# A change to a kernel

A Trainium2 kernel in raw Bass. Each change is traced through the code before it is run; then its result is given, and at the end why.

## The inputs

The reference program's inputs, by name, type and shape:

~~~text
L0_attn_x: float32 [4, 512, 128]
L0_attn_Wq: float32 [128, 128]
L0_attn_Wk: float32 [128, 128]
L0_attn_Wv: float32 [128, 128]
L0_attn_Wg: float32 [128, 128]
L0_attn_Wgk1: float32 [128, 16]
L0_attn_Wgk2: float32 [16, 128]
L0_attn_bgk2: float32 [128]
L0_attn_gamma: float32 [128]
L0_attn_beta: float32 [128]
L0_attn_Wout: float32 [128, 128]
L0_ffn_w1_w: float32 [512, 128]
L0_ffn_w1_s: float32 [512]
L0_ffn_w2_w: float32 [512, 128]
L0_ffn_w2_s: float32 [512]
L0_ffn_h1_w: float32 [512, 512]
L0_ffn_h1_s: float32 [512]
L0_ffn_h2_w: float32 [512, 512]
L0_ffn_h2_s: float32 [512]
L0_ffn_w3_w: float32 [128, 512]
L0_ffn_w3_s: float32 [128]
~~~

## The kernel

This version passes the check below. Parts that the changes do not touch are left out, as marked.

~~~python
from contextlib import ExitStack
import concourse.bass as bass
from concourse import mybir
P = 128
F32 = mybir.dt.float32
F32R = mybir.dt.float32r
ALU = mybir.AluOpType
ACT = mybir.ActivationFunctionType
EPS = 1e-5
GATE_SCALE = 1.0 / 16.0
SILU_SET, GELU_SET = "silu_and_others", "gelu_and_others"
def gla_ffn_kernel(nc, x, Wq, Wk, Wv, Wg, Wgk1, Wgk2, bgk2, gamma, beta, Wout,
                   w1_w, w1_s, w2_w, w2_s, h1_w, h1_s, h2_w, h2_s, w3_w, w3_s, out):
    B, L, HID = x.shape
    RANK = Wgk1.shape[1]
    D_HID = w1_w.shape[0]
    HEADS = 16
    DH = HID // HEADS
    TILES = L // P
    OB = D_HID // P
    assert HID == P and L == 512 and DH == 8 and OB == 4
    with ExitStack() as ctx:
        def sb(name, shape, dt=F32):
            return ctx.enter_context(nc.sbuf_tensor(name, shape, dt))
        def sem(name):
            return ctx.enter_context(nc.semaphore(name))
        def arena(name, nbytes, *tensors):
            base = -(-nc.sbuf_base // 32) * 32
            slab = sb(name, [P, nbytes // 4])
            return [nc.alloc_sbuf_tensor_at(n, shape, dt, offset=base + off) for n, shape, dt, off in tensors]
        ROW = L * 4
        x_hi, x_lo, f1_hi, f1_lo, lo_abs = arena(
            "place_f1", 2 * B * ROW, ("x_hi", [P, B, L], F32R, 0), ("x_lo", [P, B, L], F32R, B * ROW),
            ("f1_hi", [P, OB, L], F32R, 0), ("f1_lo", [P, OB, L], F32R, OB * ROW),
            ("lo_abs", [P, 2 * D_HID], F32, 2 * ROW))
# ... lines 36 to 38 left out
        w12_raw, w3_raw, out_tok = arena(
            "place_out", B * ROW, ("w12_raw", [P, 2, OB, HID], F32, 0), ("w3_raw", [P, D_HID], F32, 2 * ROW),
            ("out_tok", [P, B, TILES, HID], F32, 0))
        rep_f, ones_f, y = arena(
            "place_y", 4 * ROW, ("rep_f", [P, DH, P], F32, 0), ("ones_f", [1, L], F32, 3 * ROW), ("y", [P, 4, L], F32, 0))
        x_tok = sb("x_tok", [P, B, TILES, HID])
# ... lines 45 to 55 left out
        VECS = 4 * OB + 3
# ... lines 57 to 59 left out
        w3_col, gamma_col, beta_col = (vec_cols[:, 4 * OB + n:4 * OB + n + 1] for n in range(3))
# ... lines 61 to 64 left out
        w3_hi = sb("w3_hi", [P, OB, HID], F32R)
        w3_lo = sb("w3_lo", [P, OB, HID], F32R)
        ident = sb("ident", [P, P])
# ... lines 68 to 70 left out
        lo_any = sb("lo_any", [P, 6])
        lo_flag = sb("lo_flag", [1, 1], mybir.dt.int32)
        ones = sb("ones", [P, 1])
        half_neg = sb("half_neg", [P, TILES])
        eps = sb("eps", [P, TILES])
# ... lines 76 to 96 left out
        SLOTS = 3
        full = sb("full", [P, SLOTS, L])
        e_minus = sb("e_minus", [P, TILES])
        e_shift = sb("e_shift", [P, TILES])
        ones_row, yT = arena("place_yT", ROW, ("ones_row", [1, L], F32R, 0), ("yT", [P, L], F32, 0))
        e_stats = sb("e_stats", [P, TILES, 6])
        e_mv = sb("e_mv", [P, TILES, 2])
        e_var = sb("e_var", [P, TILES])
        e_rstd = sb("e_rstd", [P, TILES])
        A = [ctx.enter_context(nc.psum_tensor(f"att{i}", [P, L], F32)) for i in range(4)]
        F = [ctx.enter_context(nc.psum_tensor(f"ffn{i}", [P, L], F32)) for i in range(4)]
# ... lines 108 to 179 left out
        x2_kept = sem("x2_kept")
# ... lines 181 to 188 left out
        gelu_hi_ready = sem("gelu_hi_ready")
# ... lines 190 to 192 left out
        w3_ready = sem("w3_ready")
        yT_ready = sem("yT_ready")
        y_tok_ready = sem("y_tok_ready")
        e_sum_ready = sem("e_sum_ready")
        e_stats_ready = sem("e_stats_ready")
        e_mv_ready = sem("e_mv_ready")
        e_var_ready = sem("e_var_ready")
        e_rstd_ready = sem("e_rstd_ready")
        e_minus_ready = sem("e_minus_ready")
        e_shift_ready = sem("e_shift_ready")
        out_ready = sem("out_ready")
        out_stored = sem("out_stored")
        x_rows = x.rearrange("b (j p) c -> b p j c", p=P)
        out_rows = out.rearrange("b (j p) c -> b p j c", p=P)
        def tile(j):
            return slice(j * P, (j + 1) * P)
        weight_banks = []
# ... lines 210 to 219 left out
        WB = len(weight_banks)
# ... lines 221 to 224 left out
        ALL_BLOCKS = [(layer, o) for layer in range(3) for o in range(OB)]
        ON_POOL = [(0, 0), (0, 1), (0, 2)]
        ON_DVE = [n for n in ALL_BLOCKS if n not in ON_POOL]
        hidden = ((f1_hi, f1_lo), (f2_hi, f2_lo), (f1_hi, f1_lo))
        def rested(b, layer, o):
            side, order = (pool_rested, ON_POOL) if (layer, o) in ON_POOL else (dve_rested, ON_DVE)
            return side, len(order) * b + order.index((layer, o)) + 1
        def out_bank(layer, o):
            return F[((2 * o + 1) % 4, o, (o + 2) % 4)[layer]]
        def full_block(layer, o):
            if (layer, o) not in ON_POOL:
                return out_bank(layer, o)[:]
            return full[:, o % SLOTS]
        W3_BANK, Y_BANK = F[2], A[0]
        X_BANK = (A[0], F[0], F[1], F[2])
        Z_BANK = (A[3], F[3], F[0], F[1])
        KV_BANKS = ((A[1], A[2]), (F[3], F[2]), (F[3], F[2]), (F[3], F[2]))
        Q_BANK = (A[0], F[0], F[0], F[0])
        G_BANK = (F[1], F[2], F[3], F[0])
        W_BANK = (A[0], A[1], A[1], A[1], F[1], F[1], F[2], F[3], F[0], F[1], F[2])
        U_ON_DVE = (2, 3)
        block = ctx.enter_context(nc.Block())
        @block.sync
        def _(sp):
            sp.dma_start(x_tok[:, 0], x_rows[0]).then_inc(x_loaded[0], 16)
            for n, w in enumerate((Wk, Wv)):
                sp.dma_start(proj_raw[:, n, :], w).then_inc(kv_w_loaded, 16)
            sp.dma_start(wgk1[:], Wgk1).then_inc(gk_loaded, 16)
            sp.dma_start(wgk2[:], Wgk2).then_inc(gk_loaded, 16)
            sp.dma_start(bias_row[:], bgk2.rearrange("(o p) -> o p", p=P)).then_inc(gk_loaded, 16)
            for n, v in enumerate((w1_s, w2_s, h1_s, h2_s)):
                sp.dma_start(vec_rows[n * OB:(n + 1) * OB, :],
                             v.rearrange("(o p) -> o p", p=P)).then_inc(vecs_loaded, 16)
            for n, v in enumerate((w3_s, gamma, beta)):
                sp.dma_start(vec_rows[4 * OB + n:4 * OB + n + 1, :],
                             v.rearrange("(o p) -> o p", p=P)).then_inc(vecs_loaded, 16)
            sp.dma_start(x_tok[:, 1], x_rows[1]).then_inc(x_loaded[1], 16)
            for n, w in enumerate((Wq, Wg)):
                sp.dma_start(proj_raw[:, 2 + n, :], w).then_inc(qg_w_loaded, 16)
            for b in range(2, B):
                sp.dma_start(x_tok[:, b], x_rows[b]).then_inc(x_loaded[b], 16)
            for n, w in enumerate((w1_w, w2_w)):
                sp.dma_start(w12_raw[:, n], w.rearrange("(o p) c -> p o c", p=P)).then_inc(w12_loaded, 16)
            sp.dma_start(wout[:], Wout).then_inc(wout_loaded, 16)
            sp.dma_start(h_raw[:, 0], h1_w.rearrange("(o p) c -> p o c", p=P)).then_inc(h1_loaded, 16)
            sp.dma_start(h_raw[:, 1], h2_w.rearrange("(o p) c -> p o c", p=P)).then_inc(h2_loaded, 16)
            sp.dma_start(w3_raw[:], w3_w).then_inc(w3_loaded, 16)
            def store_out(b):
                sp.wait_ge(out_ready, TILES * (b + 1) + 1)
                sp.dma_start(out_rows[b], out_tok[:, b]).then_inc(out_stored, 16)
            with sp.Fori(0, B) as b:
                store_out(b)
            sp.wait_ge(out_stored, 16 * B)
        @block.gpsimd
        def _(pool):
            nc.gpsimd.memset(ident[:], 0.0).then_inc(consts_zero, 1)
            nc.gpsimd.memset(rep_f[:], 0.0).then_inc(consts_zero, 1)
            nc.gpsimd.memset(center[:], -1.0 / P).then_inc(consts_zero, 1)
            pool.wait_ge(consts_zero, 1)
            nc.gpsimd.affine_select(out=ident[:], in_=ident[:], compare_op=ALU.not_equal, fill=1.0, base=0,
                                    pattern=[[-1, P]], channel_multiplier=1).then_inc(consts_ready, 1)
            pool.wait_ge(consts_zero, 2)
            rep_v = rep_f[:].rearrange("p k (h v) -> p k h v", v=DH)
            nc.gpsimd.affine_select(out=rep_v, in_=rep_v, compare_op=ALU.not_equal, fill=1.0, base=0,
                                    pattern=[[-1, DH], [-DH, HEADS], [0, DH]],
                                    channel_multiplier=1).then_inc(consts_ready, 1)
            nc.gpsimd.memset(half_neg[:], -0.5).then_inc(consts_ready, 1)
            nc.gpsimd.memset(eps[:], EPS).then_inc(consts_ready, 1)
            nc.gpsimd.memset(ones[:], 1.0).then_inc(consts_ready, 1)
            nc.gpsimd.memset(ones_f[:], 1.0).then_inc(consts_ready, 1)
            pool.wait_ge(consts_zero, 3)
            nc.gpsimd.affine_select(out=center[:], in_=center[:], compare_op=ALU.not_equal, fill=1.0 - 1.0 / P, base=0,
                                    pattern=[[-1, P]], channel_multiplier=1).then_inc(consts_ready, 1)
            pool.wait_ge(consts_ready, 7)
            def outer_products(b, tiles):
                for j in tiles:
                    if j == 0:
                        if not (isinstance(b, int) and b == 0):
                            pool.wait_ge(uT_ready, DH * b)
                    pool.wait_ge(kv_copied, 2 * b + j // 2 + 1)
                    k_b = kv_tok[:, b, j, 0:HID].rearrange("p (h k) -> p k h", k=DH)
                    v_b = kv_tok[:, b, j, HID:2 * HID].rearrange("p (h v) -> p h v", v=DH)
                    nc.gpsimd.tensor_tensor(
                        u_tok[:, j].rearrange("p k (h v) -> p k h v", v=DH),
                        v_b.unsqueeze(1).to_broadcast([P, DH, HEADS, DH]),
                        k_b.unsqueeze(3).to_broadcast([P, DH, HEADS, DH]), ALU.mult).then_inc(u_ready, 1)
            def sum_over_k(b, ks):
                for k in ks:
                    pool.wait_ge(y_ready, DH * b + k + 1)
                    if k == 1:
                        if not (isinstance(b, int) and b == 0):
                            pool.wait_ge(oT_ready, b)
                        first = y[:, 0]
                    else:
# ... lines 319 to 321 left out
            def rstd_of(b, var, var_ready, rstd, rstd_ready):
                pool.wait_ge(var_ready, b + 1)
                nc.gpsimd.tensor_tensor(rstd[:], var[:], half_neg[:], ALU.pow).then_inc(rstd_ready, 1)
            def o_rstd_of(b):
                rstd_of(b, o_var, o_var_ready, o_rstd, o_rstd_ready)
            def r_rstd_of(b):
                rstd_of(b, r_var, r_var_ready, r_rstd, r_rstd_ready)
            def e_rstd_of(b):
                rstd_of(b, e_var, e_var_ready, e_rstd, e_rstd_ready)
                pool.wait_ge(e_rstd_ready, b + 1)
                pool.wait_ge(e_minus_ready, b + 1)
                pool.wait_ge(out_ready, TILES * b + 1)
                nc.gpsimd.tensor_tensor(e_shift[:], e_minus[:], e_rstd[:], ALU.mult).then_inc(e_shift_ready, 1)
            def rest(b, layer, o):
                pool.wait_ge(f1_hi_ready, OB * b + o + 1)
                pool.wait_ge(f1_ready, OB * b + o + 1)
                hi, lo = hidden[layer]
                nc.gpsimd.tensor_tensor(lo[:, o], full_block(layer, o), hi[:, o].bitcast(F32),
                                        ALU.subtract).then_inc(pool_rested, 1)
            def first_layer(b, f, follows):
                rest(b, 0, 0)
                rest(b, 0, 1)
                rest(b, 0, 2)
                if follows:
                    sum_over_k(b + 1, (1,))
                if f is not None:
                    e_rstd_of(f)
                if follows:
                    sum_over_k(b + 1, (2,))
            def step(a, f, follows):
                sum_over_k(a, range(3, DH - 2))
                if follows:
                    outer_products(a + 1, (0,))
                o_rstd_of(a)
                if follows:
                    outer_products(a + 1, (1, 2))
                r_rstd_of(a)
                if follows:
                    outer_products(a + 1, (3,))
                first_layer(a, f, follows)
            outer_products(0, [j for j in range(TILES) if j not in U_ON_DVE])
            sum_over_k(0, range(1, DH - 2))
            outer_products(1, (0,))
            o_rstd_of(0)
            outer_products(1, (1, 2))
            r_rstd_of(0)
            outer_products(1, (3,))
            first_layer(0, None, True)
            with pool.Fori(0, B - 2) as i:
                step(i + 1, i, True)
            step(B - 1, B - 2, False)
            e_rstd_of(B - 1)
        @block.tensor
        def _(pe):
            def three_passes(ps, wh, wl, mh, ml, start=True, stop=True, before_lo=None):
                nc.tensor.matmul(ps, wh, mh, start=start, stop=False)
                nc.tensor.matmul(ps, wl, mh, start=False, stop=False)
                if before_lo is not None:
                    pe.wait_ge(*before_lo)
                return nc.tensor.matmul(ps, wh, ml, start=False, stop=stop)
            def transpose_x(b):
                pe.wait_ge(x_loaded[b], 16)
                for j in range(TILES):
                    last = nc.tensor.transpose(X_BANK[b][:, tile(j)], x_tok[:, b, j, :], ident[:])
                last.then_inc(xT_ready, 1)
            def project_kv(b):
                if b == 0:
# ... lines 389 to 393 left out
                for pair in range(2):
                    if b == 1:
                        pe.wait_ge(*((z_log_ready, 2), (x_lo_ready, 4))[pair])
                    elif b >= 2:
                        pe.wait_ge(kv_copied, 2 * (b - 1) + pair + 1)
                    for half in range(2):
                        t = tile(2 * pair + half)
# ... lines 401 to 403 left out
                        last = nc.tensor.matmul(ps, x_lo[:, b, t], kv_h, start=False, stop=True)
                    last.then_inc(kv_ready, 1)
            def project(b, n, bank, ready):
                three_passes(bank[:], proj_hi[:, n], proj_lo[:, n], x_hi[:, b], x_lo[:, b]).then_inc(ready, 1)
# ... lines 408 to 417 left out
            def project_q(b):
                pe.wait_ge(proj_lo_ready, 3)
                if b == 1:
                    pe.wait_ge(z_log_ready, 3)
                elif b >= 2:
                    pe.wait_ge(q_lo_ready, b)
                project(b, 2, Q_BANK[b], q_ready)
            def project_g(b):
                pe.wait_ge(*((z_log_ready, 4), (kv_copied, 2 * B), (kv_copied, 2 * B - 1), (q_lo_ready, B))[b])
                project(b, 3, G_BANK[b], g_ready)
            def replicate_q(b, k):
                if k == 0:
                    if isinstance(b, int) and b == 0:
                        pe.wait_ge(q_lo_ready, 1)
                    else:
                        pe.wait_ge(x2_ready, TILES * b)
                        pe.wait_ge(e_sum_ready, b)
                elif k == 1:
                    if isinstance(b, int) and b == 0:
                        pe.wait_ge(kv_copied, 1)
                    else:
                        pe.wait_ge(x2_lo_ready, b)
                else:
                    pe.wait_ge(y_ready, DH * b + k - 1)
                nc.tensor.matmul(A[k % 2][:], rep[:, k], q_hi[:, b], start=True, stop=False)
                nc.tensor.matmul(A[k % 2][:], rep[:, k], q_lo[:, b], start=False, stop=True).then_inc(q_rep_ready, 1)
            def transpose_u(b, k):
                if k == 0:
                    pe.wait_ge(u_ready, TILES * (b + 1))
                    if not (isinstance(b, int) and b == 0):
                        pe.wait_ge(o_stats_ready, TILES * b)
                elif k == 1:
                    if isinstance(b, int) and b == 0:
                        pe.wait_ge(z_log_ready, 1)
                    else:
                        pe.wait_ge(gated, b)
                else:
                    pe.wait_ge(scanned, DH * b + k - 1)
                for j in range(TILES):
                    last = nc.tensor.transpose(A[2 + k % 2][:, tile(j)], u_tok[:, j, k], ident[:])
                last.then_inc(uT_ready, 1)
            def transpose_o(b):
                pe.wait_ge(o_ready, b + 1)
                for j in range(TILES):
                    last = nc.tensor.transpose(A[2][:, tile(j)], o_acc[:, tile(j)], ident[:])
                last.then_inc(oT_ready, 1)
            def center_o(b):
                nc.tensor.matmul(A[3][:], center[:], o_acc[:], start=True, stop=True).then_inc(centered, 1)
            def project_beta(b):
                pe.wait_ge(silu_g_ready, b + 1)
                pe.wait_ge(wout_beta_ready, 1)
                for j in range(TILES):
                    last = nc.tensor.matmul(G_BANK[b][:, tile(j)], silu_g[:, b, tile(j)], wout_beta[:], start=True, stop=True)
                last.then_inc(beta_part_ready, 1)
            def project_out(b):
                pe.wait_ge(gated, b + 1)
                if isinstance(b, int) and b == 0:
                    pe.wait_ge(wT_lo_ready, 1)
                for j in range(TILES):
                    last = nc.tensor.matmul(A[0][:, tile(j)], og[:, tile(j)], wout[:], start=True, stop=True)
                last.then_inc(r_ready, 1)
            def transpose_x2(b):
                if isinstance(b, int) and b == 0:
                    pe.wait_ge(wT_lo_ready, 4)
                for j in range(TILES):
                    pe.wait_ge(x2_ready, TILES * b + j + 1)
                    last = nc.tensor.transpose(A[1][:, tile(j)], x2[:, j], ident[:])
                last.then_inc(x2T_ready, 1)
            def bank_read(b, layer, o):
                if layer == 0:
                    pe.wait_ge(f1_ready, OB * b + o + 1)
                else:
                    pe.wait_ge(gelu_ready, 2 * OB * b + OB * (layer - 1) + o + 1)
                if (layer, o) not in ON_POOL:
                    pe.wait_ge(*rested(b, layer, o))
            def ffn_in(b, o, with_lo):
                if o == 0:
                    pe.wait_ge(x2_hi_ready, b + 1)
                if o == 1:
                    pe.wait_ge(yT_ready, b + 1)
                if o >= 2:
                    pe.wait_ge(silu_a_ready, OB * b + o - 1)
                for n, ready in ((0, a_ready), (1, b_ready)):
                    bank = F[(2 * o + n) % 4]
                    if n == 1 and o >= 2:
                        bank_read(b, 0, o - 2)
                    nc.tensor.matmul(bank[:], w12_hi[:, n, tile(o)], x2_hi[:], start=True, stop=False)
                    if with_lo:
                        nc.tensor.matmul(bank[:], w12_lo[:, n, tile(o)], x2_hi[:], start=False, stop=False)
                    if o == 0 and n == 0:
                        pe.wait_ge(x2_lo_ready, b + 1)
                    nc.tensor.matmul(bank[:], w12_hi[:, n, tile(o)], x2_lo[:], start=False,
                                     stop=True).then_inc(ready, 1)
            def ffn_hidden(b, layer, o, with_lo):
                src_hi = hidden[layer - 1][0]
                bank = out_bank(layer, o)
                if layer == 1 and o in (0, 2):
                    pe.wait_ge(silu_a_ready, OB * b + OB - 1 + o // 2)
                elif layer == 1:
                    bank_read(b, 0, OB - 2 + o // 2)
                else:
                    bank_read(b, 1, (o + 2) % OB)
                for c in range(OB):
                    if layer == 1:
                        pe.wait_ge(f1_hi_ready, OB * b + c + 1)
                    else:
                        pe.wait_ge(gelu_hi_ready, 2 * OB * b + c + 1)
                    nc.tensor.matmul(bank[:], h_hi[:, layer - 1, c, tile(o)], src_hi[:, c],
                                     start=(c == 0), stop=False)
                    if with_lo:
                        nc.tensor.matmul(bank[:], h_lo[:, layer - 1, c, tile(o)], src_hi[:, c],
                                         start=False, stop=False)
            def ffn_hidden_rest(b, layer, o):
                for c in range(OB):
                    pe.wait_ge(*rested(b, layer - 1, c))
                    last = nc.tensor.matmul(out_bank(layer, o)[:], h_hi[:, layer - 1, c, tile(o)],
                                            hidden[layer - 1][1][:, c], start=False, stop=(c == OB - 1))
                last.then_inc(hid_ready, 1)
            def ffn_out(b, with_lo):
                bank_read(b, 2, 0)
                for c in range(OB):
                    pe.wait_ge(gelu_hi_ready, 2 * OB * b + OB + c + 1)
                    nc.tensor.matmul(W3_BANK[:], w3_hi[:, c], f1_hi[:, c], start=(c == 0), stop=False)
                    if with_lo:
                        nc.tensor.matmul(W3_BANK[:], w3_lo[:, c], f1_hi[:, c], start=False, stop=False)
                for c in range(OB):
                    pe.wait_ge(*rested(b, 2, c))
                    last = nc.tensor.matmul(W3_BANK[:], w3_hi[:, c], f1_lo[:, c], start=False, stop=(c == OB - 1))
                last.then_inc(w3_ready, 1)
            def transpose_y(b):
                pe.wait_ge(yT_ready, b + 2)
                for j in range(TILES):
                    last = nc.tensor.transpose(Y_BANK[:, tile(j)], yT[:, tile(j)], ident[:])
                last.then_inc(y_tok_ready, 1)
            def weight_bank(n):
                blocks, _, _, loaded = weight_banks[n]
                pe.wait_ge(*loaded)
                pe.wait_ge(*((y_ready, DH - 1), (y_ready, DH), (wT_lo_ready, 2), (wT_lo_ready, 3),
                             (beta_part_added, 1), (wT_lo_ready, 5), (beta_part_added, 2), (beta_part_added, 3),
                             (beta_part_added, 4), (wT_lo_ready, 6), (wT_lo_ready, 7))[n])
                for j, w in enumerate(blocks):
                    last = nc.tensor.transpose(W_BANK[n][:, tile(j)], w, ident[:])
                last.then_inc(wT_ready, 1)
            def count_lo():
                pe.wait_ge(lo_any_ready, 1)
                for n in range(len(lo_groups)):
                    last = nc.tensor.matmul(A[1][0:1, 0:1], lo_any[:, n:n + 1], ones[:], start=(n == 0),
                                            stop=(n == len(lo_groups) - 1))
                last.then_inc(lo_count_ready, 1)
            def first_layer(b, f, with_lo, follows):
                ffn_in(b, 0, with_lo)
                ffn_in(b, 1, with_lo)
                if f is not None:
                    transpose_y(f)
                ffn_in(b, 2, with_lo)
                ffn_in(b, 3, with_lo)
                if follows:
                    replicate_q(b + 1, 0)
                    replicate_q(b + 1, 1)
                    transpose_u(b + 1, 2)
                    replicate_q(b + 1, 2)
                    transpose_u(b + 1, 3)
            def step(a, f, with_lo, follows):
                ffn_hidden(f, 1, 0, with_lo)
                transpose_u(a, 4)
                replicate_q(a, 3)
                ffn_hidden_rest(f, 1, 0)
                transpose_u(a, 5)
                ffn_hidden(f, 1, 1, with_lo)
                replicate_q(a, 4)
                transpose_u(a, 6)
                ffn_hidden_rest(f, 1, 1)
                replicate_q(a, 5)
                transpose_u(a, 7)
                ffn_hidden(f, 1, 2, with_lo)
                replicate_q(a, 6)
                ffn_hidden_rest(f, 1, 2)
                replicate_q(a, 7)
                ffn_hidden(f, 1, 3, with_lo)
                ffn_hidden_rest(f, 1, 3)
                transpose_o(a)
                center_o(a)
                ffn_hidden(f, 2, 0, with_lo)
                ffn_hidden_rest(f, 2, 0)
                project_out(a)
                ffn_hidden(f, 2, 1, with_lo)
                ffn_hidden_rest(f, 2, 1)
                ffn_hidden(f, 2, 2, with_lo)
                ffn_hidden_rest(f, 2, 2)
                ffn_hidden(f, 2, 3, with_lo)
                ffn_hidden_rest(f, 2, 3)
                transpose_x2(a)
                if follows:
                    transpose_u(a + 1, 0)
                    transpose_u(a + 1, 1)
                ffn_out(f, with_lo)
                first_layer(a, f, with_lo, follows)
            def rows(with_lo):
                with pe.Fori(0, B - 2) as i:
                    step(i + 1, i, with_lo, True)
                step(B - 1, B - 2, with_lo, False)
                for layer in (1, 2):
                    for o in range(OB):
                        ffn_hidden(B - 1, layer, o, with_lo)
                        ffn_hidden_rest(B - 1, layer, o)
                ffn_out(B - 1, with_lo)
                transpose_y(B - 1)
            pe.wait_ge(consts_ready, 1)
            transpose_x(0)
            pe.wait_ge(gk_loaded, 48)
            nc.tensor.transpose(A[3][0:RANK, 0:P], wgk1[:], ident[:]).then_inc(gk1T_ready, 1)
            pe.wait_ge(gk1T_copied, 1)
            nc.tensor.matmul(A[3][:, P:2 * P], wgk1T[:], wgk2[:], start=True, stop=True).then_inc(gk12_ready, 1)
            project_kv(0)
            pe.wait_ge(vecs_loaded, 16 * 7)
            nc.tensor.transpose(F[3][:, 0:VECS], vec_rows[:], ident[0:VECS, 0:VECS]).then_inc(vecs_turned, 1)
            project_z(0)
            project_q(0)
            transpose_x(1)
# ... lines 637 to 673 left out
            project_g(3)
            weight_bank(4)
            project_beta(1)
            project_beta(2)
            transpose_x2(0)
            project_beta(3)
            for n in range(5, WB):
                weight_bank(n)
            transpose_u(1, 0)
            transpose_u(1, 1)
            pe.wait_ge(wT_lo_ready, WB - 1)
            ffn_in(0, 0, True)
            pe.wait_ge(wT_lo_ready, WB)
            for o in range(1, OB):
                ffn_in(0, o, True)
            count_lo()
            replicate_q(1, 0)
            transpose_u(1, 2)
            pe.wait_ge(lo_flag_ready, 1)
            has_lo = pe.value_load(lo_flag[0:1, 0:1], min_val=0, max_val=1)
            replicate_q(1, 1)
            replicate_q(1, 2)
            transpose_u(1, 3)
            with pe.If(has_lo):
                rows(True)
            with pe.Else():
                rows(False)
        @block.scalar
        def _(act):
            def round_x(b):
                act.wait_ge(xT_ready, b + 1)
                nc.scalar.copy(x_hi[:, b], X_BANK[b][:]).then_inc(x_hi_ready, 1)
            def copy_kv(b):
                for pair in range(2):
                    act.wait_ge(kv_ready, 2 * b + pair + 1)
                    nc.scalar.copy(kv_tok[:, b, 2 * pair:2 * pair + 2, :].rearrange("p j c -> p (j c)"),
                                   KV_BANKS[b][pair][:]).then_inc(kv_copied, 1)
            def round_q(b):
                act.wait_ge(q_ready, b + 1)
                nc.scalar.copy(q_hi[:, b], Q_BANK[b][:]).then_inc(q_hi_ready, 1)
            def log_part(b):
                act.wait_ge(z_ready, b + 1)
                if b >= 2:
                    act.wait_ge(z_log_ready, b - 1)
                z = z_a[:, b % 2]
                nc.scalar.activation(z, Z_BANK[b][:], ACT.Abs).then_inc(z_abs_ready, 1)
                act.wait_ge(z_abs_ready, b + 1)
                nc.scalar.activation(z, z, ACT.Exp, scale=-1.0).then_inc(z_exp_ready, 1)
                act.wait_ge(z_exp_ready, b + 1)
                nc.scalar.activation(z, z, ACT.Ln, bias=1.0).then_inc(z_ln_ready, 1)
            def gates(b):
                act.wait_ge(z_log_ready, b + 1)
                nc.scalar.activation(gate[:, b], gate[:, b], ACT.Exp, scale=GATE_SCALE).then_inc(gate_ready, 1)
            def silu_of_g(b):
                act.wait_ge(g_ready, b + 1)
                nc.scalar.activation(silu_g[:, b], G_BANK[b][:], ACT.Silu).then_inc(silu_g_ready, 1)
            def fold_beta():
                act.wait_ge(wout_loaded, 16)
                nc.scalar.activation(wout_beta[:], wout[:], ACT.Identity, scale=beta_col).then_inc(wout_beta_ready, 1)
            def keep_x2(b):
                act.wait_ge(x2_ready, TILES * (b + 1))
                nc.scalar.copy(x_tok[:, b], x2[:]).then_inc(x2_kept, 1)
            def round_x2(b):
                act.wait_ge(x2T_ready, b + 1)
                if not (isinstance(b, int) and b == 0):
                    act.wait_ge(b_ready, OB * b)
                nc.scalar.copy(x2_hi[:], A[1][:]).then_inc(x2_hi_ready, 1)
# ... lines 741 to 748 left out
            def ffn_round(b, o):
                act.wait_ge(f1_ready, OB * b + o + 1)
                nc.scalar.copy(f1_hi[:, o], full_block(0, o)).then_inc(f1_hi_ready, 1)
            def ffn_gelu(b, layer, o):
                n = 2 * OB * b + OB * (layer - 1) + o + 1
                if layer == 2 and o == 0:
                    act.wait_ge(hid_ready, 2 * OB * b + OB)
                act.wait_ge(hid_ready, n)
                bank = out_bank(layer, o)
                nc.scalar.activation(hidden[layer][0][:, o], bank[:], ACT.Gelu,
                                     scale=scales[:, 1 + layer, o:o + 1]).then_inc(gelu_hi_ready, 1)
                act.wait_ge(gelu_hi_ready, n)
                nc.scalar.activation(full_block(layer, o), bank[:], ACT.Gelu,
                                     scale=scales[:, 1 + layer, o:o + 1]).then_inc(gelu_ready, 1)
            def scale_y(b):
                act.wait_ge(w3_ready, b + 1)
                nc.scalar.activation(yT[:], W3_BANK[:], ACT.Identity, scale=w3_col).then_inc(yT_ready, 1)
            def out_normalise(b):
                act.wait_ge(e_rstd_ready, b + 1)
                act.wait_ge(e_shift_ready, b + 1)
                for j in range(TILES):
                    nc.scalar.activation(out_tok[:, b, j], out_tok[:, b, j], ACT.Identity, scale=e_rstd[:, j:j + 1],
                                         bias=e_shift[:, j:j + 1]).then_inc(out_ready, 1)
# ... lines 772 to 780 left out
            def weight_bank_hi(n):
                act.wait_ge(wT_ready, n + 1)
                nc.scalar.copy(weight_banks[n][1], W_BANK[n][:]).then_inc(wT_hi_ready, 1)
            def first_layer(b, f):
                for o in range(OB):
                    ffn_silu(b, o)
                    if o >= 1:
                        ffn_round(b, o - 1)
                ffn_round(b, OB - 1)
                nc.scalar.preload_act_table_set(GELU_SET)
                keep_x2(b)
                if f is not None:
                    out_normalise(f)
            def step(a, f):
                for o in range(OB):
                    ffn_gelu(f, 1, o)
                ffn_gelu(f, 2, 0)
                ffn_gelu(f, 2, 1)
                ffn_gelu(f, 2, 2)
                ffn_gelu(f, 2, 3)
                round_x2(a)
                nc.scalar.preload_act_table_set(SILU_SET)
                scale_y(f)
                first_layer(a, f)
# ... lines 805 to 871 left out
            act.wait_ge(lo_summed, len(lo_groups))
            ffn_round(0, 2)
            ffn_round(0, 3)
            nc.scalar.preload_act_table_set(GELU_SET)
            keep_x2(0)
            with act.Fori(0, B - 2) as i:
                step(i + 1, i)
            step(B - 1, B - 2)
            last_row = B - 1
            for layer in (1, 2):
                for o in range(OB):
                    ffn_gelu(last_row, layer, o)
            scale_y(last_row)
            out_normalise(last_row)
        @block.vector
        def _(dve):
            def rest_of_x(b):
                dve.wait_ge(x_hi_ready, b + 1)
                nc.vector.tensor_tensor(x_lo[:, b], X_BANK[b][:], x_hi[:, b].bitcast(F32),
                                        ALU.subtract).then_inc(x_lo_ready, 1)
            def outer_product(j):
                dve.wait_ge(kv_copied, j // 2 + 1)
                k_b = kv_tok[:, 0, j, 0:HID].rearrange("p (h k) -> p k h", k=DH)
                v_b = kv_tok[:, 0, j, HID:2 * HID].rearrange("p (h v) -> p h v", v=DH)
                nc.vector.tensor_tensor(
                    u_tok[:, j].rearrange("p k (h v) -> p k h v", v=DH),
                    v_b.unsqueeze(1).to_broadcast([P, DH, HEADS, DH]),
                    k_b.unsqueeze(3).to_broadcast([P, DH, HEADS, DH]), ALU.mult).then_inc(u_ready, 1)
            def log_gate(b):
                dve.wait_ge(z_ln_ready, b + 1)
                nc.vector.scalar_tensor_tensor(gate[:, b], Z_BANK[b][:], 0.0, z_a[:, b % 2], ALU.min,
                                               ALU.subtract).then_inc(z_log_ready, 1)
            def rest_of_q(b):
                dve.wait_ge(q_hi_ready, b + 1)
                nc.vector.tensor_tensor(q_lo[:, b], Q_BANK[b][:], q_hi[:, b].bitcast(F32),
                                        ALU.subtract).then_inc(q_lo_ready, 1)
            def scan(b, k):
                dve.wait_ge(uT_ready, DH * b + k + 1)
                if k == 0:
                    dve.wait_ge(gate_ready, b + 1)
                if k >= 2:
                    dve.wait_ge(y_ready, DH * b + k - 1)
                elif not (isinstance(b, int) and b == 0):
                    dve.wait_ge(y_ready, DH * b)
                nc.vector.tensor_tensor_scan(state[:, k % 2], gate[:, b], A[2 + k % 2][:], 0.0,
                                             ALU.mult, ALU.add).then_inc(scanned, 1)
            def read_out(b, k):
                dve.wait_ge(q_rep_ready, DH * b + k + 1)
                dve.wait_ge(scanned, DH * b + k + 1)
                if k >= 4:
                    dve.wait_ge(summed, (DH - 3) * b + max(k - 4, 1))
                elif not (isinstance(b, int) and b == 0):
                    dve.wait_ge(summed, (DH - 3) * b)
                    dve.wait_ge(o_ready, b)
                nc.vector.tensor_tensor(y[:, k % 4], A[k % 2][:], state[:, k % 2], ALU.mult).then_inc(y_ready, 1)
            def last_sums(b):
                dve.wait_ge(y_ready, DH * (b + 1))
                nc.vector.tensor_tensor(y[:, 3], y[:, 2], y[:, 3], ALU.add).then_inc(pair_ready, 1)
                dve.wait_ge(summed, (DH - 3) * (b + 1))
                dve.wait_ge(pair_ready, b + 1)
                nc.vector.tensor_tensor(o_acc[:], o_acc[:], y[:, 3], ALU.add).then_inc(o_ready, 1)
            def token_stats(b, bank, stats, stats_ready):
                for j in range(TILES):
                    nc.vector.bn_stats(stats[:, j], bank[:, tile(j)]).then_inc(stats_ready, 1)
            def mean_and_variance(b, stats, stats_ready, mv, mv_ready, var, var_ready):
                dve.wait_ge(stats_ready, TILES * (b + 1))
                dve.sem_inc(stats_seen, 1)
                for j in range(TILES):
                    nc.vector.bn_aggr(mv[:, j], stats[:, j]).then_inc(mv_ready, 1)
                dve.wait_ge(mv_ready, TILES * (b + 1))
                nc.vector.tensor_tensor(var[:], mv[:, :, 1], eps[:], ALU.add).then_inc(var_ready, 1)
            def normalise(dst, dst_ready, bank, mv, rstd):
                for j in range(TILES):
                    nc.vector.tensor_scalar(dst[:, j], bank[:, tile(j)], mv[:, j, 0:1], rstd[:, j:j + 1],
                                            ALU.subtract, ALU.mult).then_inc(dst_ready, 1)
            def o_statistics(b):
                dve.wait_ge(oT_ready, b + 1)
                token_stats(b, A[2], o_stats, o_stats_ready)
                mean_and_variance(b, o_stats, o_stats_ready, o_mv, o_mv_ready, o_var, o_var_ready)
            def add_beta_part(b):
                dve.wait_ge(beta_part_ready, b + 1)
                row = x_tok[:, b].rearrange("p j c -> p (j c)")
                nc.vector.tensor_tensor(row, G_BANK[b][:], row, ALU.add).then_inc(beta_part_added, 1)
# ... lines 955 to 973 left out
            def x2_normalise(b):
                dve.wait_ge(r_rstd_ready, b + 1)
                if not (isinstance(b, int) and b == 0):
                    dve.wait_ge(x2T_ready, b)
                    dve.wait_ge(x2_kept, b)
                normalise(x2, x2_ready, A[0], r_mv, r_rstd)
            def rest_of_x2(b):
                dve.wait_ge(x2_hi_ready, b + 1)
                nc.vector.tensor_tensor(x2_lo[:], A[1][:], x2_hi[:].bitcast(F32), ALU.subtract).then_inc(x2_lo_ready, 1)
            def ffn_product(b, o):
                bank = F[(2 * o + 1) % 4]
                dve.wait_ge(b_ready, OB * b + o + 1)
                dve.wait_ge(silu_a_ready, OB * b + o + 1)
                nc.vector.scalar_tensor_tensor(full_block(0, o), bank[:], scales[:, 1, o:o + 1], full[:, o % SLOTS],
                                               ALU.mult, ALU.mult).then_inc(f1_ready, 1)
            def rest(b, layer, o):
                if (layer, o) in ON_POOL:
                    return
                if layer == 0:
                    dve.wait_ge(f1_hi_ready, OB * b + o + 1)
                else:
                    dve.wait_ge(gelu_ready, 2 * OB * b + OB * (layer - 1) + o + 1)
                hi, lo = hidden[layer]
                nc.vector.tensor_tensor(lo[:, o], full_block(layer, o), hi[:, o].bitcast(F32),
                                        ALU.subtract).then_inc(dve_rested, 1)
            def add_x2(b):
                dve.wait_ge(y_tok_ready, b + 1)
                dve.wait_ge(x2_kept, b + 1)
                nc.vector.tensor_tensor(out_tok[:, b].rearrange("p j c -> p (j c)"), Y_BANK[:],
                                        x_tok[:, b].rearrange("p j c -> p (j c)"), ALU.add).then_inc(e_sum_ready, 1)
            def e_statistics(b):
                dve.wait_ge(e_sum_ready, b + 2)
                dve.sem_inc(stats_seen, 1)
                token_stats(b, out_tok[:, b].rearrange("p j c -> p (j c)"), e_stats, e_stats_ready)
            def e_mean_and_variance(b):
                mean_and_variance(b, e_stats, e_stats_ready, e_mv, e_mv_ready, e_var, e_var_ready)
                nc.vector.tensor_scalar(e_minus[:], e_mv[:, :, 0], -1.0, 1.0, ALU.mult,
                                        ALU.mult).then_inc(e_minus_ready, 1)
            def flag_lo():
                dve.wait_ge(lo_count_ready, 1)
                nc.vector.tensor_scalar(lo_flag[:], A[1][0:1, 0:1], 1.0, 0.0, ALU.min,
                                        ALU.max).then_inc(lo_flag_ready, 1)
                dve.wait_ge(lo_flag_ready, 1)
            def weight_bank_lo(n):
                dve.wait_ge(wT_hi_ready, n + 1)
                _, hi, lo, _ = weight_banks[n]
                nc.vector.tensor_tensor(lo, W_BANK[n][:], hi.bitcast(F32), ALU.subtract).then_inc(wT_lo_ready, 1)
            def first_layer(b, f, follows):
                ffn_product(b, 0)
                ffn_product(b, 1)
                if f is not None:
                    add_x2(f)
                ffn_product(b, 2)
                if follows:
                    read_out(b + 1, 0)
                ffn_product(b, 3)
                if follows:
                    scan(b + 1, 2)
                    read_out(b + 1, 1)
                rest(b, 0, 3)
                if follows:
                    scan(b + 1, 3)
                if f is not None:
                    e_statistics(f)
                if follows:
                    read_out(b + 1, 2)
                if f is not None:
                    e_mean_and_variance(f)
            def step(a, f, follows):
                scan(a, 4)
                read_out(a, 3)
                scan(a, 5)
                read_out(a, 4)
                scan(a, 6)
                read_out(a, 5)
                rest(f, 1, 0)
                scan(a, 7)
                read_out(a, 6)
                read_out(a, 7)
                last_sums(a)
                rest(f, 1, 1)
                rest(f, 1, 2)
                o_statistics(a)
                rest(f, 1, 3)
                apply_gate(a)
                add_x(a)
                rest(f, 2, 0)
                rest(f, 2, 1)
                x2_normalise(a)
                rest(f, 2, 2)
                rest(f, 2, 3)
                rest_of_x2(a)
                if follows:
                    scan(a + 1, 0)
                if follows:
                    scan(a + 1, 1)
                first_layer(a, f, follows)
# ... lines 1071 to 1124 left out
            rest_of_x2(0)
            add_beta_part(2)
            add_beta_part(3)
            for n in range(5, WB):
                weight_bank_lo(n)
            scan(1, 0)
            scan(1, 1)
            dve.wait_ge(wT_lo_ready, WB)
            dve.sem_inc(out_ready, 1)
            dve.sem_inc(e_sum_ready, 1)
            dve.sem_inc(yT_ready, 1)
            ffn_product(0, 0)
            ffn_product(0, 1)
            ffn_product(0, 2)
            dve.wait_ge(lo_summed, len(lo_groups))
            nc.vector.tensor_scalar(lo_any[:], lo_sums[:], 0.0, 1.0, ALU.not_equal, ALU.mult).then_inc(lo_any_ready, 1)
            ffn_product(0, 3)
            flag_lo()
            rest(0, 0, OB - 1)
            read_out(1, 0)
            scan(1, 2)
            read_out(1, 1)
            scan(1, 3)
            read_out(1, 2)
            with dve.Fori(0, B - 2) as i:
                step(i + 1, i, True)
            step(B - 1, B - 2, False)
            last_row = B - 1
            for layer in (1, 2):
                for o in range(OB):
                    rest(last_row, layer, o)
            add_x2(last_row)
            e_statistics(last_row)
            e_mean_and_variance(last_row)
_INS = ['L0_attn_x', 'L0_attn_Wq', 'L0_attn_Wk', 'L0_attn_Wv', 'L0_attn_Wg', 'L0_attn_Wgk1', 'L0_attn_Wgk2',
        'L0_attn_bgk2', 'L0_attn_gamma', 'L0_attn_beta', 'L0_attn_Wout', 'L0_ffn_w1_w', 'L0_ffn_w1_s',
        'L0_ffn_w2_w', 'L0_ffn_w2_s', 'L0_ffn_h1_w', 'L0_ffn_h1_s', 'L0_ffn_h2_w', 'L0_ffn_h2_s',
        'L0_ffn_w3_w', 'L0_ffn_w3_s']
def kernel(**inputs):
    import numpy as np
    import concourse.bacc as bacc
    from concourse.bass_utils import run_bass_kernel_spmd
    nc = bacc.Bacc("TRN2", target_bir_lowering=False, num_devices=1)
    arrays, args = {}, []
    for name in _INS:
        a = np.ascontiguousarray(inputs[name])
        arrays[f"in_{name}"] = a
        args.append(nc.dram_tensor(f"in_{name}", a.shape, mybir.dt.from_np(a.dtype), kind="ExternalInput").ap())
    out = nc.dram_tensor("out_0", inputs['L0_attn_x'].shape, F32, kind="ExternalOutput").ap()
# ... lines 1174 to 1177 left out
~~~

## The check

Each version is built for the chip and then run in the instruction-level simulator with its race detector on. The run must end, and the outputs must be finite and agree with the reference within bounds. A version can fail by a data race, a semaphore race, a deadlock, NaN or inf, wrong values, a read of memory that it has not written, or a refusal by the build. The simulator fills memory that was never written with NaN and refuses most reads of bytes that still belong to an earlier tile.

## Change 1, to the kernel above

~~~diff
--- before.py
+++ after.py
@@ -236,6 +236,9 @@
                 return out_bank(layer, o)[:]
             return full[:, o % SLOTS]
         W3_BANK, Y_BANK = F[2], A[0]
+        HALVES = (slice(0, L // 2), slice(L // 2, L))
+        LAST_W3 = (F[2], F[3])
+        LAST_Y = (A[0], A[1])
         X_BANK = (A[0], F[0], F[1], F[2])
         Z_BANK = (A[3], F[3], F[0], F[1])
         KV_BANKS = ((A[1], A[2]), (F[3], F[2]), (F[3], F[2]), (F[3], F[2]))
@@ -272,9 +275,13 @@
             def store_out(b):
                 sp.wait_ge(out_ready, TILES * (b + 1) + 1)
                 sp.dma_start(out_rows[b], out_tok[:, b]).then_inc(out_stored, 16)
-            with sp.Fori(0, B) as b:
+            with sp.Fori(0, B - 1) as b:
                 store_out(b)
-            sp.wait_ge(out_stored, 16 * B)
+            for h in range(2):
+                pair = slice(2 * h, 2 * h + 2)
+                sp.wait_ge(out_ready, TILES * (B - 1) + 2 * (h + 1) + 1)
+                sp.dma_start(out_rows[B - 1][:, pair], out_tok[:, B - 1, pair]).then_inc(out_stored, 16)
+            sp.wait_ge(out_stored, 16 * (B + 1))
         @block.gpsimd
         def _(pool):
             nc.gpsimd.memset(ident[:], 0.0).then_inc(consts_zero, 1)
@@ -370,7 +377,16 @@
             with pool.Fori(0, B - 2) as i:
                 step(i + 1, i, True)
             step(B - 1, B - 2, False)
-            e_rstd_of(B - 1)
+            for h in range(2):
+                pair = slice(2 * h, 2 * h + 2)
+                pool.wait_ge(e_var_ready, B + h)
+                nc.gpsimd.tensor_tensor(e_rstd[:, pair], e_var[:, pair], half_neg[:, pair],
+                                        ALU.pow).then_inc(e_rstd_ready, 1)
+                pool.wait_ge(e_rstd_ready, B + h)
+                pool.wait_ge(e_minus_ready, B + h)
+                pool.wait_ge(out_ready, TILES * (B - 1) + 1)
+                nc.gpsimd.tensor_tensor(e_shift[:, pair], e_minus[:, pair], e_rstd[:, pair],
+                                        ALU.mult).then_inc(e_shift_ready, 1)
         @block.tensor
         def _(pe):
             def three_passes(ps, wh, wl, mh, ml, start=True, stop=True, before_lo=None):
@@ -544,6 +560,25 @@
                     pe.wait_ge(*rested(b, 2, c))
                     last = nc.tensor.matmul(W3_BANK[:], w3_hi[:, c], f1_lo[:, c], start=False, stop=(c == OB - 1))
                 last.then_inc(w3_ready, 1)
+            def last_out(with_lo):
+                b = B - 1
+                for h, half in enumerate(HALVES):
+                    bank_read(b, 2, h)
+                    for c in range(OB):
+                        pe.wait_ge(gelu_hi_ready, 2 * OB * b + OB + c + 1)
+                        nc.tensor.matmul(LAST_W3[h][:, half], w3_hi[:, c], f1_hi[:, c, half], start=(c == 0), stop=False)
+                        if with_lo:
+                            nc.tensor.matmul(LAST_W3[h][:, half], w3_lo[:, c], f1_hi[:, c, half], start=False, stop=False)
+                    for c in range(OB):
+                        pe.wait_ge(*rested(b, 2, c))
+                        last = nc.tensor.matmul(LAST_W3[h][:, half], w3_hi[:, c], f1_lo[:, c, half], start=False,
+                                                stop=(c == OB - 1))
+                    last.then_inc(w3_ready, 1)
+                for h in range(2):
+                    pe.wait_ge(yT_ready, b + 2 + h)
+                    for j in (2 * h, 2 * h + 1):
+                        last = nc.tensor.transpose(LAST_Y[h][:, tile(j)], yT[:, tile(j)], ident[:])
+                    last.then_inc(y_tok_ready, 1)
             def transpose_y(b):
                 pe.wait_ge(yT_ready, b + 2)
                 for j in range(TILES):
@@ -560,8 +595,9 @@
                 last.then_inc(wT_ready, 1)
             def count_lo():
                 pe.wait_ge(lo_any_ready, 1)
+                bank_read(0, 0, OB - 1)
                 for n in range(len(lo_groups)):
-                    last = nc.tensor.matmul(A[1][0:1, 0:1], lo_any[:, n:n + 1], ones[:], start=(n == 0),
+                    last = nc.tensor.matmul(F[3][0:1, 0:1], lo_any[:, n:n + 1], ones[:], start=(n == 0),
                                             stop=(n == len(lo_groups) - 1))
                 last.then_inc(lo_count_ready, 1)
             def first_layer(b, f, with_lo, follows):
@@ -620,8 +656,7 @@
                     for o in range(OB):
                         ffn_hidden(B - 1, layer, o, with_lo)
                         ffn_hidden_rest(B - 1, layer, o)
-                ffn_out(B - 1, with_lo)
-                transpose_y(B - 1)
+                last_out(with_lo)
             pe.wait_ge(consts_ready, 1)
             transpose_x(0)
             pe.wait_ge(gk_loaded, 48)
@@ -683,17 +718,18 @@
             transpose_u(1, 1)
             pe.wait_ge(wT_lo_ready, WB - 1)
             ffn_in(0, 0, True)
+            replicate_q(1, 0)
             pe.wait_ge(wT_lo_ready, WB)
-            for o in range(1, OB):
-                ffn_in(0, o, True)
+            ffn_in(0, 1, True)
+            replicate_q(1, 1)
+            ffn_in(0, 2, True)
+            transpose_u(1, 2)
+            ffn_in(0, 3, True)
+            replicate_q(1, 2)
+            transpose_u(1, 3)
             count_lo()
-            replicate_q(1, 0)
-            transpose_u(1, 2)
             pe.wait_ge(lo_flag_ready, 1)
             has_lo = pe.value_load(lo_flag[0:1, 0:1], min_val=0, max_val=1)
-            replicate_q(1, 1)
-            replicate_q(1, 2)
-            transpose_u(1, 3)
             with pe.If(has_lo):
                 rows(True)
             with pe.Else():
@@ -881,8 +917,15 @@
             for layer in (1, 2):
                 for o in range(OB):
                     ffn_gelu(last_row, layer, o)
-            scale_y(last_row)
-            out_normalise(last_row)
+            for h, half in enumerate(HALVES):
+                act.wait_ge(w3_ready, B + h)
+                nc.scalar.activation(yT[:, half], LAST_W3[h][:, half], ACT.Identity, scale=w3_col).then_inc(yT_ready, 1)
+            for h in range(2):
+                act.wait_ge(e_rstd_ready, B + h)
+                act.wait_ge(e_shift_ready, B + h)
+                for j in (2 * h, 2 * h + 1):
+                    nc.scalar.activation(out_tok[:, last_row, j], out_tok[:, last_row, j], ACT.Identity,
+                                         scale=e_rstd[:, j:j + 1], bias=e_shift[:, j:j + 1]).then_inc(out_ready, 1)
         @block.vector
         def _(dve):
             def rest_of_x(b):
@@ -1011,7 +1054,7 @@
                                         ALU.mult).then_inc(e_minus_ready, 1)
             def flag_lo():
                 dve.wait_ge(lo_count_ready, 1)
-                nc.vector.tensor_scalar(lo_flag[:], A[1][0:1, 0:1], 1.0, 0.0, ALU.min,
+                nc.vector.tensor_scalar(lo_flag[:], F[3][0:1, 0:1], 1.0, 0.0, ALU.min,
                                         ALU.max).then_inc(lo_flag_ready, 1)
                 dve.wait_ge(lo_flag_ready, 1)
             def weight_bank_lo(n):
@@ -1134,17 +1177,17 @@
             dve.sem_inc(e_sum_ready, 1)
             dve.sem_inc(yT_ready, 1)
             ffn_product(0, 0)
+            read_out(1, 0)
             ffn_product(0, 1)
+            scan(1, 2)
             ffn_product(0, 2)
+            read_out(1, 1)
             dve.wait_ge(lo_summed, len(lo_groups))
             nc.vector.tensor_scalar(lo_any[:], lo_sums[:], 0.0, 1.0, ALU.not_equal, ALU.mult).then_inc(lo_any_ready, 1)
             ffn_product(0, 3)
+            scan(1, 3)
+            rest(0, 0, OB - 1)
             flag_lo()
-            rest(0, 0, OB - 1)
-            read_out(1, 0)
-            scan(1, 2)
-            read_out(1, 1)
-            scan(1, 3)
             read_out(1, 2)
             with dve.Fori(0, B - 2) as i:
                 step(i + 1, i, True)
@@ -1153,9 +1196,23 @@
             for layer in (1, 2):
                 for o in range(OB):
                     rest(last_row, layer, o)
-            add_x2(last_row)
-            e_statistics(last_row)
-            e_mean_and_variance(last_row)
+            for h in range(2):
+                pair = slice(2 * h, 2 * h + 2)
+                dve.wait_ge(y_tok_ready, B + h)
+                dve.wait_ge(x2_kept, B)
+                nc.vector.tensor_tensor(out_tok[:, last_row, pair].rearrange("p j c -> p (j c)"),
+                                        LAST_Y[h][:, HALVES[h]], x_tok[:, last_row, pair].rearrange("p j c -> p (j c)"),
+                                        ALU.add).then_inc(e_sum_ready, 1)
+                dve.wait_ge(e_sum_ready, B + 1 + h)
+                for j in (2 * h, 2 * h + 1):
+                    nc.vector.bn_stats(e_stats[:, j], out_tok[:, last_row, j]).then_inc(e_stats_ready, 1)
+                dve.wait_ge(e_stats_ready, TILES * last_row + 2 * (h + 1))
+                for j in (2 * h, 2 * h + 1):
+                    nc.vector.bn_aggr(e_mv[:, j], e_stats[:, j]).then_inc(e_mv_ready, 1)
+                dve.wait_ge(e_mv_ready, TILES * last_row + 2 * (h + 1))
+                nc.vector.tensor_tensor(e_var[:, pair], e_mv[:, pair, 1], eps[:, pair], ALU.add).then_inc(e_var_ready, 1)
+                nc.vector.tensor_scalar(e_minus[:, pair], e_mv[:, pair, 0], -1.0, 1.0, ALU.mult,
+                                        ALU.mult).then_inc(e_minus_ready, 1)
 _INS = ['L0_attn_x', 'L0_attn_Wq', 'L0_attn_Wk', 'L0_attn_Wv', 'L0_attn_Wg', 'L0_attn_Wgk1', 'L0_attn_Wgk2',
         'L0_attn_bgk2', 'L0_attn_gamma', 'L0_attn_beta', 'L0_attn_Wout', 'L0_ffn_w1_w', 'L0_ffn_w1_s',
         'L0_ffn_w2_w', 'L0_ffn_w2_s', 'L0_ffn_h1_w', 'L0_ffn_h1_s', 'L0_ffn_h2_w', 'L0_ffn_h2_s',
~~~

### Trace

1. The diff in order.
- Names: `HALVES` = columns 0:256 and 256:512; `LAST_W3` = F[2], F[3]; `LAST_Y` = A[0], A[1].
- SP: loop over B-1 rows, then two stores of the last row by tile pair; final `out_stored` 16*(B+1).
- Pool: last `e_rstd`/`e_shift` in two pairs.
- PE: new `last_out` (w3_ready, yT_ready, y_tok_ready); `count_lo` moves from A[1] to F[3] behind `bank_read(0, 0, 3)`; tail uses `last_out`; the prologue interleaves `ffn_in(0, o)` with `replicate_q(1, 0..2)` and `transpose_u(1, 2..3)`.
- ACT: last `scale_y` and normalise by halves.
- DVE: `flag_lo` reads F[3]; prologue reordered; last sum, stats and variance by pairs, without `stats_seen`.
B is 4, since the `X_BANK` tuples hold four rows and step(B - 1, ...) ends the loop.

2. SP counts. `out_ready` starts with one from `dve.sem_inc(out_ready, 1)`. Rows 0 to 2 add 12, giving 13. The last row waits for 12+2+1=15 and 12+4+1=17. ACT increments once for each tile in order 0,1,2,3, so 15 means that tiles 0 and 1 are finished. `out_stored`: 3*16+2*16=80=16*(B+1). Both sides of each store are [128, 2, 128]. Only the complete total is waited for, so shared DMA increments do no harm.

3. Prologue, PE against A[0] and A[1]. `replicate_q(1, 0)` writes A[0] after `x2_ready` 4 and `e_sum_ready` 1. Can e_sum_ready 1 arrive? DVE issues it after `wT_lo_ready` WB and scan(1, 0), scan(1, 1). PE has already issued every weight bank and transpose_u(1, 0), (1, 1), so it arrives. `x2_ready` 4 means that x2_normalise(0) has finished reading A[0]. `replicate_q(1, 1)` writes A[1] after `x2_lo_ready` 1, when rest_of_x2(0) has read it. Is the flag count still in A[1]? No: count_lo now writes F[3], so the old dependency on lo_flag_ready is unnecessary. Inputs q_hi/q_lo of row 1 are ready: `project_g(3)` waited on `q_lo_ready` B earlier.

4. Prologue by hand.
- PE ffn_in(0,0), replicate(1,0): q_rep_ready 9.
- DVE ffn_product(0,0): f1_ready 1. read_out(1,0): q_rep 9, scanned 9, `summed` 5, o_ready 1; y_ready becomes 9. Pool makes summed 5 in `sum_over_k(0, range(1, DH - 2))`, ahead of its first_layer.
- PE ffn_in(0,1), replicate(1,1): q_rep 10.
- PE ffn_in(0,2): silu_a_ready 1, then f1_ready 1 before rewriting F[1]. Then transpose_u(1,2) waits scanned 9 and fills A[2]: uT_ready 11.
- DVE ffn_product(0,1) needs only b_ready 2; scan(1,2) needs uT 11 and y_ready 9. PE needed only f1_ready 1 to reach that transpose, so no cycle.
- DVE ffn_product(0,2), read_out(1,1): q_rep 10, scanned 10; y_ready 10.
- PE ffn_in(0,3): silu_a_ready 2 and f1_ready 2. replicate(1,2) needs y_ready 9; transpose_u(1,3) needs scanned 10, giving uT 12.
- DVE ffn_product(0,3) needs b_ready 4; scan(1,3) needs uT 12 and y_ready 10.
Every wait names something earlier in this order.

5. Could the ACT side of `lo_summed` hang? Its order around sum_lo is left out. Printed lines show that DVE still waits for lo_summed between ffn_product(0,2) and ffn_product(0,3). The operations inserted ahead of it depend on PE work reached without f1_ready 3, so ACT gains no new circular dependency that can be seen.

6. F[3] for the count. out_bank(0,3) = F[(2*3+1)%4] = F[3], holding ffn_product(0,3)'s result. Its readers are ACT's ffn_round(0,3) and DVE's rest(0,0,3). bank_read waits f1_ready 4 and `dve_rested` 1, since (0,3) is first in ON_DVE. The DVE rest itself waits f1_hi_ready 4, which covers the ACT read. Does DVE reach it before blocking on the count? Yes: `rest(0, 0, OB - 1)` is now above `flag_lo()`. With the old order this would deadlock; the new order closes it. The [1,1] fp32 PSUM read is legal for VectorE and is its only tensor input. PE waits lo_flag_ready 1 before any ffn_hidden, so F[3] is not overwritten early.

7. read_out(1,2) closes the DVE prologue: q_rep 11 came before count_lo. state[:,1] is rewritten by scan(1,3) only after y_ready 10. Pool's sums need y_ready 10 and 11, both provided. The loop is entered with the same totals as before.

8. `last_out`, b=3. out_bank(2,0)=F[2], out_bank(2,1)=F[3]; `bank_read(b, 2, h)` waits for gelu_ready and rested of exactly these blocks. Half 0 accumulates in F[2][:, 0:256], half 1 in F[3][:, 256:512]. The Trainium skill's PSUM page says a first_mm clears written bits over the whole bank in the written quadrants; each group has its own bank, so neither clears the other. ACT reads F[2] while PE writes F[3]: different banks, no collision. Each output is 256 fp32, within one bank. All f1_lo blocks are guarded by rested(b, 2, c).

9. yT. Ready count before the last row is 1+3=4; halves make 5 and 6, and PE waits b+2+h = 5, 6. w3_ready: 4 and 5 against ACT's B+h. The earlier transpose_y(2) read yT; it precedes the w3 matmuls on PE, whose matmuls complete in program order. ACT writing half 1 and PE reading half 0 touch disjoint bytes.

10. LAST_Y. A[1] was last read by rest_of_x2(3), covered by x2_lo_ready 4 in ffn_in(3,0). `follows` is False in the last step, so no replicate or transpose_u intervenes. A[0] was last read by add_x2(2); PE has since waited for dve_rested increments of row 3, later in DVE order. DVE reading A[0] overlaps only PE writes of A[1].

11. DVE tail. y_tok_ready 4, 5 match B+h. e_sum_ready starts at 1, has 4 after three rows, then 5 and 6, matching B+1+h. e_stats_ready and e_mv_ready wait 14 and 16. These self-waits cover the same-engine read-after-write that the VectorE page warns DRAIN does not. x2_kept B is the fourth keep_x2. Shapes: [P,256] sums, [P,2] for e_mv[:, pair, 1], eps, e_var, e_minus.

12. Removed `stats_seen` increments: does something need them? They stood between a wait and a bn instruction. No printed line waits on that semaphore; some waits could stand in the omitted parts. o_statistics already issues bn_stats directly behind a wait. The data ordering comes from the retained waits; an unseen waiter remains a small residual risk.

13. Pool tail. e_var_ready, e_rstd_ready and e_minus_ready go 4, 5. May pow overwrite e_rstd[:, 0:2] while ACT normalises row 2? e_var_ready 4 follows y_tok 4, yT_ready 5, an ACT instruction behind out_normalise(2) in a strict FIFO. e_shift also waits out_ready 13. Pair 1 writes columns 2:4 while ACT reads 0:2. Overwriting e_var and e_minus on DVE is ordered by the same chain: ACT's row 2 normalise waited e_shift_ready 3.

14. ACT in-place normalise of pair h follows e_rstd_ready B+h, hence after bn_stats read that pair. DVE's pair 1 sum and the pair 0 store touch other tiles.

15. Weighing: no fault is found. The riskiest new access is the count written into F[3], closed by `bank_read(0, 0, OB - 1)` together with rest moved ahead of flag_lo. The next is A[1] as second Y bank, closed by x2_lo_ready. What remains is the omitted ACT order and stats_seen. The forecast is that the version should pass.

Verdict before the run: it passes the check (chance of passing: 85 in 100).

### Result

The version passed the check.

## Why change 1 passed

A near version deadlocked:

~~~text
DeadlockException: Deadlock detected!
simulate(): machine quiescent with 32 timeline(s) still parked — deadlock:
  Core 0: DVE waits for PE, PE waits for DVE.
  The program has branches, so an instruction said to be still to come may never run.
  Core 0: DVE is stuck at I-3170 (TensorScalarPtr, kernel.py:1056): lo_count_ready (Sem130) is 0 and must be >= 1. PE I-780 (Matmult, kernel.py:5
~~~

From that version to this one:

~~~diff
--- before.py
+++ after.py
@@ -385,4 +385,5 @@
                 pool.wait_ge(e_rstd_ready, B + h)
                 pool.wait_ge(e_minus_ready, B + h)
+                pool.wait_ge(out_ready, TILES * (B - 1) + 1)
                 nc.gpsimd.tensor_tensor(e_shift[:, pair], e_minus[:, pair], e_rstd[:, pair],
                                         ALU.mult).then_inc(e_shift_ready, 1)
@@ -1186,6 +1187,6 @@
             ffn_product(0, 3)
             scan(1, 3)
+            rest(0, 0, OB - 1)
             flag_lo()
-            rest(0, 0, OB - 1)
             read_out(1, 2)
             with dve.Fori(0, B - 2) as i:
~~~

The easiest place to break was the lo count. `count_lo` now writes `F[3][0:1, 0:1]`, and `out_bank(0, 3)` is also F[3], which still holds `ffn_product(0, 3)`'s result. PE therefore runs `bank_read(0, 0, OB - 1)`, waiting for `f1_ready` 4 and, as (0, 3) is first in `ON_DVE`, `dve_rested` 1. That increment comes only from DVE's `rest(0, 0, OB - 1)`. This version issues it before `flag_lo()`, whose first act is `dve.wait_ge(lo_count_ready, 1)`.

The near version had the two lines swapped. Its message shows DVE stuck with `lo_count_ready (Sem130) is 0 and must be >= 1`, and PE waiting for DVE. DVE waited for the count, while the increment PE needed lay behind that wait in DVE's own stream. The message is cut off before PE's wait, so `dve_rested` as that wait is likely, read from the code.

The deciding rule comes from the code: an increment that the other engine needs must precede a wait on that engine's answer. The other differing line, `pool.wait_ge(out_ready, TILES * (B - 1) + 1)`, waits for 13, row 2's normalise before `e_shift` is overwritten. It plays no part in this deadlock, and its absence alone is not run.

On a chip. No chip run of this version is shown, and a pass in the simulator leaves that open.

The trace in hindsight. The forecast was right. Step 6 decided it: it placed the count in F[3], recounted here as (2*3+1)%4 = 3, found `dve_rested` 1, and said that the old order of `rest` and `flag_lo` would deadlock, which the near run showed. One detail of step 4 is false: `ffn_product(0, 1)` needs not only `b_ready` 2 but also `silu_a_ready` 2, which ACT supplies, and `ffn_product(0, 3)` likewise needs `silu_a_ready` 4; this does not change the forecast. The recounted values hold: `out_ready` 15 and 17, `out_stored` 80, `yT_ready` 5 and 6, `e_sum_ready` 5 and 6, `e_stats_ready` 14 and 16, and `uT_ready` 11 and 12 in the prologue. Steps 5 and 12 leaned partly on left-out lines, for ACT's order around `lo_summed` and for a possible waiter on `stats_seen`. The pass settles both doubts for the simulator: neither hangs there.

To carry over. When a scratch result moves into a bank that still holds live data and the writer gains a wait for that bank's reader, check that the reading engine issues its read before it blocks on the scratch result.
